# A change to a kernel

A Trainium2 kernel in raw Bass. Each change is traced through the code before it is run; then its result is given, and at the end why.

## The inputs

The reference program's inputs, by name, type and shape:

~~~text
L0_attn_u: float32 [8, 512, 128]
L0_attn_dt: float32 [64]
L0_attn_A: float32 [64]
L0_attn_Bmat: float32 [128, 64]
L0_attn_C: float32 [64, 128]
L0_attn_D: float32 [128]
L0_attn_norm_w: float32 [128]
L0_ffn_w_red: float32 [128, 16]
L0_ffn_wg: float32 [8, 16]
L0_ffn_W1: float32 [8, 128, 256]
L0_ffn_b1: float32 [8, 256]
L0_ffn_W2: float32 [8, 256, 128]
L0_ffn_b2: float32 [8, 128]
L0_c: float32 [8, 128]
L0_wmod: float32 [128, 768]
L1_attn_Wq: float32 [1024, 128]
L1_attn_Wk: float32 [1024, 128]
L1_attn_Wv: float32 [1024, 128]
L1_attn_Wlr: float32 [32, 128]
L1_attn_Wbeta: float32 [32, 128]
L1_attn_Wo: float32 [128, 1024]
L1_attn_W_in_init: float32 [1, 64, 16, 64]
L1_attn_W_out_init: float32 [1, 64, 16, 64]
L1_ffn_Wg: float32 [128, 8]
L1_ffn_W1: float32 [8, 128, 512]
L1_ffn_b1: float32 [8, 512]
L1_ffn_W2: float32 [8, 512, 128]
L1_ffn_b2: float32 [8, 128]
L1_c: float32 [8, 128]
L1_wmod: float32 [128, 768]
~~~

## The kernel

This version passes the check below. Parts that the changes do not touch are left out, as marked.

~~~python
from contextlib import ExitStack
import concourse.bass as bass
from concourse import mybir
ALU = mybir.AluOpType
ACT = mybir.ActivationFunctionType
AX_X = mybir.AxisListType.X
F32 = mybir.dt.float32
BF16 = mybir.dt.bfloat16
I32 = mybir.dt.int32
ds = bass.ds
P = 128
B, L, C = 8, 512, 128
BP = B // 2
CH = 64
NC = L // CH
T = BP * NC
TU = T - BP
TZ = TU + BP // 2
W8 = NC * C
S = 64
E = 8
F0 = 256
F1 = 512
CAP = 256
H, D = 16, 64
HP = H // 2
HD = H * D
# ... lines 28 to 34 stand in the diff
class Chain:
    def __init__(self, eng, sem):
        self.eng, self.sem, self.base, self.k = eng, sem, 0, 0
    def link(self, ins):
        ins.then_inc(self.sem, 1)
        self.k += 1
        self.eng.wait_ge(self.sem, self.base + self.k)
    def enter(self, i, per):
        self.outer, self.per = self.base + self.k, per
        self.base, self.k = self.outer + i * per, 0
    def step(self):
        assert self.k == self.per, (self.k, self.per)
        self.base, self.k = self.outer, 0
# ... lines 48 to 50 left out
        self.base = self.outer + n * self.per
def program(nc, A):
    ctx = ExitStack()
    with ctx:
        def sb(name, shape, dt=F32):
            return ctx.enter_context(nc.sbuf_tensor(name, shape, dt))
        def sem(name):
            return ctx.enter_context(nc.semaphore(name))
        x_sb = sb("x_sb", [P, T * C])
        mod = [sb(f"mod{l}", [P, BP * 6 * C]) for l in range(2)]
        ident = sb("ident", [P, P])
        ones_f = sb("ones_f", [P, P])
        hT = sb("hT", [P, (T + 1) * P])
        w_qkv = sb("w_qkv", [P, 3 * HD])
        w_o = sb("w_o", [P, HP * C])
        small = sb("small", [P, 512])
        masks = sb("masks", [P, 5 * P], BF16)
        before, before_own, all_ones, own_ones, first_half = (masks[:, n * P:(n + 1) * P] for n in range(5))
        pair_no = sb("pair_no", [P, 2 * T], BF16)
        iota_b = sb("iota_b", [P, 8 * P], BF16)
# ... lines 71 to 76 stand in the diff
            v = arena[:, at:at + n]
            return v if dt is F32 else v.bitcast(dt)
        sums, var, rstd = small[:, 0:T], small[:, 32:32 + T], small[:, 64:64 + T]
        ln_eps, rms_eps = small[:, 96:97], small[:, 97:98]
        dt2, a2, dts, decay = (small[:, 98 + n:99 + n] for n in range(4))
        dt_terms = small[:, 102:106]
        mod_cols = [small[:, 448 + 32 * l:480 + 32 * l] for l in range(2)]
        psum = ctx.enter_context(nc.psum_tensor("psum", [P, 4096], F32))
        ps = [psum[:, 1024 * i:1024 * (i + 1)] for i in (0, 2, 1, 3)]
        xn = [[view(2048 * k + 1024 * u, W8) for u in range(2)] for k in range(2)]
        h_rows = [view(4096 + 1024 * u, W8) for u in range(2)]
        sq = view(6144, W8)
# ... lines 89 to 116 left out
        route = sb("route", [P, 1024])
        mx, m2, slot_f, tile_f, row_f, score, e_sum, n_tiles, t_end, t_start = (route[:, 32 * n:32 * n + 32] for n in range(10))
        wk, pos, e_of, keep = (route[:, 320 + 64 * n:384 + 64 * n] for n in range(4))
        id_f = route[:, 576:656]
        ids_i = route[:, 656:696].bitcast(I32)
        t_exp_i = route[:, 696:736].bitcast(I32)
        slot_i = route[:, 736:800].bitcast(I32)
        tile_i = route[:, 800:832].bitcast(I32)
        t_exp_f = route[:, 864:904]
        b1c = route[:, 848:864]
        wg1 = route[:, 992:1000]
        w1s = view(24064, E * F1)
        w2s = view(19840, E * F1)
        b1t, b2b = view(14336, E * 4), view(14400, E * C)
        pick1, sh1, pr1, sh2 = view(15488, 256), view(15744, 256), view(16000, 256), view(17536, 256)
        oh1, up_to = view(16256, 256, BF16), view(16512, 256, BF16)
        numbers, rhs1 = view(17024, 512, BF16), view(18752, 1024, BF16)
# ... lines 134 to 147 stand in the diff
        hq = view(6144, T * P)
        qk = [view(2048 * u, 2048) for u in range(2)]
        th = [view(4096 + 1024 * u, 1024) for u in range(2)]
        vT = [view(6144 + 1024 * u, 1024) for u in range(2)]
# ... lines 152 to 168 left out
        phase_end, passed = sem("phase_end"), sem("passed")
        x_in = [sem(f"x_in{bp}") for bp in range(BP)]
        c_in, dt_in, a0_in = sem("c_in"), sem("dt_in"), sem("a0_in")
        wm_in = [sem(f"wm_in{l}") for l in range(2)]
        fr_measured, fr_var, fr_std, fr_rates, fr_normed, fr_normed_too, fr_turned, fr_hT = (
            [sem(f"fr_{n}{k}") for k in range(2)] for n in ("measured", "var", "std", "rates", "normed", "normed_too", "turned", "hT"))
        fr_back, fr_rows = sem("fr_back"), sem("fr_rows")
        consts_made, dve_step, pool_step = sem("consts_made"), sem("dve_step"), sem("pool_step")
        cond_tanh, cond_spread = sem("cond_tanh"), sem("cond_spread")
        mod_mm, mod_out, cols_set = sem("mod_mm"), sem("mod_out"), sem("cols_set")
        h_ready = sem("h_ready")
# ... lines 180 to 182 left out
        a0_exp, a0_par, a0_sq, a0_up, a0_rms, a0_rec, a0_scaled, a0_scan, a0_spread, a0_y, a0_gates, a0_shifted, a0_added = (
            sem("a0_" + n) for n in ("exp", "par", "sq", "up", "rms", "rec", "scaled", "scan", "spread", "y", "gates", "shifted", "added"))
        a1_w, wlb_in = sem("a1_w"), sem("wlb_in")
        group_taken, group_measured, group_var, group_std, group_rated, group_normed, group_turned, group_hT, group_tok, group_tanh, group_summed, group_rates = (
            sem("group_" + n) for n in ("taken", "measured", "var", "std", "rated", "normed", "turned", "hT", "tok", "tanh", "summed", "rates"))
        own_set, group_scored, group_gated = sem("own_set"), sem("group_scored"), sem("group_gated")
        pe_z, pe_a, pe_vt, pe_kt, pe_pv, pe_pq, pe_pk, pe_pt, pe_ow, pe_wt, pe_gout, pe_y, pe_gin = (
            sem("pe_" + n) for n in ("z", "a", "vt", "kt", "pv", "pq", "pk", "pt", "ow", "wt", "gout", "y", "gin"))
        w_set, eye_set = sem("w_set"), sem("eye_set")
        z_maxed, z_added, mean_step, am_done = (sem(n) for n in ("z_maxed", "z_added", "mean_step", "am_done"))
        z_centered, z_summed, pk_norm, pq_norm, silu_q, silu_k, g_done, wout_new, y_scaled, win_new = (
            sem(n) for n in ("z_centered", "z_summed", "pk_norm", "pq_norm", "silu_q", "silu_k", "g_done", "wout_new", "y_scaled", "win_new"))
        z_exp, vT_out, tanh_q, tanh_k, vtok_out, ktok_out, ptok_out, oT_out, woutT_out = (
            sem(n) for n in ("z_exp", "vT_out", "tanh_q", "tanh_k", "vtok_out", "ktok_out", "ptok_out", "oT_out", "woutT_out"))
        v_scaled, k_scaled, wout_dec, win_dec, x_added = (sem(n) for n in ("v_scaled", "k_scaled", "wout_dec", "win_dec", "x_added"))
        h_stored = [sem(f"h_stored{u}") for u in range(2)]
        lg_mm, lg_out, ex_done, oh_done, cnt_done, rhs_ready, ids_mm, gw = (
# ... lines 200 to 207 stand in the diff
        x_turned, xg_ready, h_mm, hb_ready, hg_ready, w1_chosen, o_mm, o_ready = (
            sem("ex_" + n) for n in ("x_turned", "xg_ready", "h_mm", "hb_ready", "hg_ready", "w1_chosen", "o_mm", "o_ready"))
        o_stored = [sem(f"o_stored{u}") for u in range(2)]
        back_in = [sem(f"back_in{u}") for u in range(2)]
# ... lines 212 to 220 stand in the diff
        def mod_of(l, bp, j):
            return mod[l][:, ds(bp * (6 * C) + j * C, C)]
        def over_tiles(ap, n=NC):
            return ap.unsqueeze(1).to_broadcast([P, n, C])
# ... lines 225 to 227 left out
        def after(eng, sem, n):
            if n > 0:
                eng.wait_ge(sem, n)
# ... lines 231 to 247 left out
        def group_tiles(c):
            x3 = x_sb[:, :].rearrange("p (b t c) -> p b t c", b=BP, t=NC)[:, :, c, :]
            return back[c % 2].rearrange("p (b c) -> p b c", c=C), x3, mod[0][:, :].rearrange("p (b j c) -> p b j c", j=6, c=C)[:, :, GB, :]
        def second_rows(c):
            rows = hT[:, 0:T * P].rearrange("p (b t c) -> p b t c", b=BP, t=NC)[:, :, c, :]
            m = mod[1][:, :].rearrange("p (b j c) -> p b j c", j=6, c=C)
            return rows, m[:, :, CB, :], m[:, :, SB, :]
        def hot_of(hot, t):
            return hot[:, t // 8 * (8 * P):(t // 8 + 1) * (8 * P)].rearrange("p (s t) -> p t s", t=8)[:, t % 8, :]
# ... lines 257 to 262 left out
        def _(sp):
            col = lambda v: v.rearrange("(a b) -> a b", b=1)
            row = lambda v: v.rearrange("(a b) -> a b", a=1)
            def load_x(bp):
                for be in range(2):
                    sp.dma_start(x_sb[be * CH:(be + 1) * CH, bp * W8:(bp + 1) * W8].rearrange("p (t c) -> p t c", c=C),
                                 A["L0_attn_u"][2 * bp + be].rearrange("(t p) c -> p t c", p=CH)).then_inc(x_in[bp], 16)
            load_x(0)
            for l in range(2):
                sp.dma_start(ct[:, 8 * l:8 * l + 8], A[f"L{l}_cT"]).then_inc(c_in, 16)
            for be in range(2):
                half = slice(be * S, be * S + S)
                sp.dma_start(dt2[half], col(A["L0_attn_dt"])).then_inc(dt_in, 16)
                sp.dma_start(a2[half], col(A["L0_attn_A"])).then_inc(dt_in, 16)
            sp.dma_start(wm[0], A["L0_wmod"]).then_inc(wm_in[0], 16)
            load_x(1)
            sp.dma_start(bmat, A["L0_attn_Bmat"]).then_inc(a0_in, 16)
            sp.dma_start(normw, col(A["L0_attn_norm_w"])).then_inc(a0_in, 16)
            for be in range(2):
                sp.dma_start(cmat[be * S:be * S + S], A["L0_attn_C"]).then_inc(a0_in, 16)
            sp.dma_start(d_bc, row(A["L0_attn_D"]).to_broadcast([P, C])).then_inc(a0_in, 16)
            load_x(2)
            sp.dma_start(wg_s[0:E, :], A["L0_ffn_wg"]).then_inc(gw, 16)
            sp.dma_start(wred_t[0:16, :], A["L0_ffn_w_redT"]).then_inc(gw, 16)
            load_x(3)
            sp.dma_start(wm[1], A["L1_wmod"]).then_inc(wm_in[1], 16)
            sp.dma_start(w1a.rearrange("c (e f) -> c e f", e=E), A["L0_ffn_W1"].rearrange("e c f -> c e f")).then_inc(f0_w, 16)
            sp.dma_start(w2a.rearrange("r (e j c) -> r e j c", e=E, j=2),
                         A["L0_ffn_W2"].rearrange("e (j r) c -> r e j c", r=P)).then_inc(f0_w, 16)
            sp.dma_start(b1c, A["L0_b1_cols"]).then_inc(f0_w, 16)
            sp.dma_start(b2a, A["L0_ffn_b2"].rearrange("(a e) f -> a (e f)", a=1).to_broadcast([P, E * C])).then_inc(f0_w, 16)
            for n, w in enumerate(("Wq", "Wk", "Wv")):
                sp.dma_start(w_qkv[:, n * HD:(n + 1) * HD], A[f"L1_attn_{w}T"]).then_inc(a1_w, 16)
# ... lines 296 to 300 left out
            def load_w_in(bp):
                for be in range(2):
                    half = slice(be * 512, be * 512 + 512)
                    for r in range(2):
                        sp.dma_start(w_in[bp][r * D:(r + 1) * D, half].rearrange("d (p c) -> d p c", c=D),
                                     A["W_inT"].rearrange("(p r) d c -> r d p c", r=2)[r]).then_inc(w_set, 16)
# ... lines 307 to 319 left out
            for bp in range(BP):
                sp.wait_ge(fr_rows, bp + 1)
                sp.dma_start(h_dram[0][bp * NC * P:(bp + 1) * NC * P, :].rearrange("(t p) c -> p t c", p=P),
                             h_rows[bp % 2].rearrange("p (t c) -> p t c", c=C)).then_inc(h_stored[bp % 2], 16)
# ... lines 324 to 327 left out
            sp.dma_start(w_lb[:, 0:32], A["L1_attn_WlrT"]).then_inc(wlb_in, 16)
            sp.dma_start(w_lb[:, 32:64], A["L1_rate_cols"]).then_inc(wlb_in, 16)
            load_w_in(3)
            load_w_out(3)
            def store_group(g, u, t0, t1):
                sp.wait_ge(o_ready, g * GRP + t1 + 1)
# ... lines 334 to 338 left out
            store_group(TILES0 // GRP - 2, 0, 0, GRP)
            for t in range(0, GRP, 2):
                store_group(TILES0 // GRP - 1, 1, t, t + 2)
            for u in range(2):
# ... lines 343 to 358 stand in the diff
            sp.dma_start(w1s.rearrange("c (e f) -> c e f", e=E), A["L1_ffn_W1"].rearrange("e c f -> c e f")).then_inc(f1_b, 16)
# ... lines 360 to 379 stand in the diff
            chain.link(pool.memset(ident[:, :], 0.0))
            chain.link(pool.memset(ones_f[:, :], 1.0))
            chain.link(pool.memset(ln_eps, LN_EPS))
            chain.link(pool.memset(rms_eps, RMS_EPS))
            chain.link(pool.memset(hT[:, T * P:(T + 1) * P], 0.0))
            chain.link(pool.affine_select(out=ident[:, :], in_=ident[:, :], compare_op=ALU.not_equal, fill=1.0, base=0,
                               pattern=[[-1, P]], channel_multiplier=1))
            chain.link(pool.memset(masks[:, :], 1.0))
            chain.link(pool.memset(part_no, 0.0))
            chain.link(pool.affine_select(out=masks[:, 0:2 * P].rearrange("q (k p) -> q k p", k=2), in_=masks[:, 0:2 * P].rearrange("q (k p) -> q k p", k=2),
                               compare_op=ALU.is_gt, fill=0.0, base=0, pattern=[[0, 2], [1, P]], channel_multiplier=-1))
            chain.link(pool.memset(before_own[0:CH, CH:P], 0.0))
            chain.link(pool.memset(own_ones[0:CH, CH:P], 0.0))
            chain.link(pool.memset(own_ones[CH:P, 0:CH], 0.0))
            chain.link(pool.memset(first_half[CH:P, :], 0.0))
            chain.link(pool.memset(first_half[0:CH, 0:CH], 0.0))
            imprecise = dict(allow_small_or_imprecise_dtypes=True)
            chain.link(pool.iota(iota_b[:, :], pattern=[[1, P], [0, 8]], base=0, channel_multiplier=0, **imprecise))
# ... lines 398 to 404 stand in the diff
            chain.link(pool.memset(batch_bit[CH:P], 1.0))
            pool.sem_inc(consts_made, 1)
            for u in range(2):
                chain.link(pool.memset(xs[u], 0.0))
                pool.sem_inc(o_stored[u], 16)
            pool.sem_inc(consts_made, 1)
            def add_d(bp):
                pool.wait_ge(a0_gates, 2)
                pool.wait_ge(fr_normed[0], bp + 1)
                pool.wait_ge(fr_normed_too[0], bp + 1)
                pool.tensor_tensor(tiles(x_sb, bp), tiles(x_sb, bp), over_tiles(d_gated[bp]), ALU.add).then_inc(a0_shifted, 1)
            def norm_too(k, bp):
                pool.wait_ge(fr_rates[k], bp + 1)
# ... lines 418 to 422 left out
                last.then_inc(fr_normed_too[k], 1)
# ... lines 424 to 444 left out
            def rows_of(table, n):
                return bass.IndirectOffsetOnAxis(ap=table[:, n:n + 1], axis=0)
            def gather_back(n):
# ... lines 448 to 450 left out
                pool.indirect_dma_start(back[c % 2][:, bp * C:(bp + 1) * C], None, o_dram[:, :], rows_of(slot_i, bp * NC + c),
                                        bounds_check=TILES0 * P - 1, oob_is_err=False).then_inc(back_in[c % 2], 16)
            pool.wait_ge(tokens_set, BP + 1)
            for u in range(2):
                pool.wait_ge(h_stored[u], 32)
            for g in range(TILES0 // GRP):
# ... lines 457 to 460 left out
                for t in range(GRP):
                    pool.indirect_dma_start(gx[g % 4][:, t * C:(t + 1) * C], None, h_dram[0][:, :], rows_of(ids_i, g * GRP + t),
                                            bounds_check=B * L - 1, oob_is_err=False).then_inc(gathered[u], 16)
# ... lines 464 to 470 left out
            def decay(w, k, t, done):
                w4 = w[t % BP].rearrange("r (b p c) -> r b p c", b=2, c=D)
                d4 = wd[:, tile_of(t) * 32:tile_of(t) * 32 + 32].rearrange("r (b k p) -> r k b p", b=2, k=2)[:, k]
                pool.tensor_tensor(w4, w4, d4.unsqueeze(3).to_broadcast([P, 2, HP, D]), ALU.mult).then_inc(done, 1)
# ... lines 475 to 494 left out
            def normalise_p(t, k, done):
# ... lines 496 to 502 left out
                pool.tensor_tensor(z4, z4, r3.unsqueeze(3).to_broadcast([P, 8, 2, CH]), ALU.mult).then_inc(done, 1)
# ... lines 504 to 506 left out
            def add_y(t):
                pool.wait_ge(y_scaled, t + 1)
                x = x_sb[:, tile_of(t) * C:(tile_of(t) + 1) * C]
                pool.tensor_tensor(x, x, y_gated, ALU.add).then_inc(x_added, 1)
# ... lines 511 to 519 left out
            def second_scale(c):
                rows, scale, shift = second_rows(c)
                pool.wait_ge(n2_normed, BP + c + 1)
                pool.tensor_tensor(rows, rows, scale, ALU.mult).then_inc(n2_scaled, 1)
            def second_shift(c):
                rows, scale, shift = second_rows(c)
                pool.wait_ge(n2_scaled, BP + c + 1)
                pool.tensor_tensor(rows, rows, shift, ALU.add).then_inc(h_ready, 1)
# ... lines 528 to 566 left out
            second_shift(NC - 3)
            add_y(TU + 1)
            add_y(TU + 2)
            second_scale(NC - 2)
            add_y(TU + 3)
# ... lines 572 to 578 stand in the diff
                for t in range(2):
                    pool.indirect_dma_start(gx1[e][:, t * C:(t + 1) * C], None, h_dram[1][:, :], rows_of(ids_i, e + E * t),
# ... lines 581 to 593 stand in the diff
                    fetch_rows(e + AHEAD)
            finish(pool, 3)
        @block.scalar
        def _(act):
            act.wait_ge(c_in, 32)
            act.activation(cth, ct, ACT.Tanh, scale=0.5).then_inc(cond_tanh, 1)
            act.wait_ge(dt_in, 64)
            act.activation(dt_terms[:, 0:1], dt2, ACT.Exp, scale=-1.0).then_inc(a0_exp, 1)
            act.wait_ge(a0_par, 1)
            act.activation(decay, dt_terms[:, 3:4], ACT.Exp, scale=-1.0).then_inc(a0_exp, 1)
            act.wait_ge(consts_made, 1)
            def root(k, bp):
                a, b = bp * NC, (bp + 1) * NC
                act.wait_ge(fr_var[k], bp + 1)
                act.activation(rstd[:, a:b], var[:, a:b], ACT.Sqrt, bias=ln_eps, scale=1.0 / C).then_inc(fr_std[k], 1)
            def norm(k, bp):
                act.wait_ge(fr_rates[k], bp + 1)
                after(act, fr_turned[k], bp - 1)
                for t in range(ACT_TILES):
                    n = bp * NC + t
                    last = act.activation(xn[k][bp % 2][:, t * C:(t + 1) * C], x_sb[:, n * C:(n + 1) * C], ACT.Identity,
                                          scale=rstd[:, n:n + 1], bias=sums[:, n:n + 1])
                last.then_inc(fr_normed[k], 1)
            def columns_out(l):
                act.wait_ge(mod_mm, 1 + (2 * BP + 1) * l)
                act.activation(mod_cols[l], ps[1][:, 0:32], ACT.Copy).then_inc(mod_out, 1)
# ... lines 620 to 623 left out
            def first_hT(bp):
                act.wait_ge(cols_set, 1)
                act.wait_ge(fr_turned[0], bp + 1)
                for be in range(2):
                    b = 2 * bp + be
                    last = act.activation(hT[:, bp * W8 + be * L:bp * W8 + (be + 1) * L], ps[bp % 2][:, be * L:(be + 1) * L], ACT.Identity,
                                          scale=mod_cols[0][:, b:b + 1], bias=mod_cols[0][:, B + b:B + b + 1])
                last.then_inc(fr_hT[0], 1)
            def squares(bp):
                after(act, a0_up, bp)
                for be in range(2):
                    b = 2 * bp + be
                    last = act.activation(sq[:, be * L:(be + 1) * L], ps[bp % 2][:, be * L:(be + 1) * L], ACT.Square,
                                          scale=mod_cols[0][:, b:b + 1], bias=mod_cols[0][:, B + b:B + b + 1])
                last.then_inc(a0_sq, 1)
            def rms_and_up(bp):
                act.wait_ge(a0_up, bp + 1)
                after(act, a0_scan, bp - 1)
                act.activation(rms[bp % 2], ps[2][:, L:2 * L], ACT.Sqrt, bias=rms_eps, scale=1.0 / C).then_inc(a0_rms, 1)
                act.activation(ups[bp % 2], ps[2][:, 0:L], ACT.Copy).then_inc(a0_rms, 1)
# ... lines 644 to 652 left out
            def second_hT(bp):
                act.wait_ge(fr_turned[1], bp + 1)
                for be in range(2):
                    b = 2 * bp + be
                    last = act.activation(hT[:, bp * W8:(bp + 1) * W8].rearrange("c (t e n) -> c e t n", e=2, n=CH)[:, be],
                                          ps[3 if bp == BP - 1 else 0][:, be * L:(be + 1) * L].rearrange("c (t n) -> c t n", n=CH), ACT.Identity,
                                          scale=mod_cols[0][:, 2 * B + b:2 * B + b + 1], bias=mod_cols[0][:, 3 * B + b:3 * B + b + 1])
# ... lines 660 to 719 left out
            def gelu(g, u):
                of = experts_of(act, g)
                for t, e in enumerate(of):
                    if t % 2 == 0:
                        act.wait_ge(h_mm, g * GRP + t + 2)
                    for j in range(2):
                        at = (2 * t + j) * P
# ... lines 727 to 738 left out
            def second_norm(c):
# ... lines 740 to 744 left out
                for bp in range(BP):
                    t = bp * NC + c
                    last = act.activation(hT[:, t * P:(t + 1) * P], x_sb[:, t * C:(t + 1) * C], ACT.Identity,
                                          scale=n2_rstd[c % 2][:, bp:bp + 1], bias=n2_bias[c % 2][:, bp:bp + 1])
# ... lines 749 to 756 left out
            def group_norm(c):
                act.wait_ge(group_rated, c + 1)
                act.wait_ge(group_turned, c - 1 + BP)
                for bp in range(BP):
                    t = bp * NC + c
                    last = act.activation(group_x[:, bp * C:(bp + 1) * C], x_sb[:, t * C:(t + 1) * C], ACT.Identity,
                                          scale=group_rstd[:, bp:bp + 1], bias=group_bias[:, bp:bp + 1])
                last.then_inc(group_normed, 1)
            def group_hT_out(c):
                act.wait_ge(group_turned, c + BP)
                for b in range(B):
                    bp, be = divmod(b, 2)
                    at = (bp * NC + c) * P + be * CH
                    last = act.activation(hT[:, at:at + CH], ps[1][:, 512 + b * CH:512 + (b + 1) * CH], ACT.Identity,
                                          scale=mod_cols[1][:, b:b + 1], bias=mod_cols[1][:, B + b:B + b + 1])
# ... lines 772 to 817 left out
            def first_norm(bp):
                return act.activation(group_x[:, bp * C:(bp + 1) * C], x_sb[:, bp * W8:bp * W8 + C], ACT.Identity,
                                      scale=group_rstd[:, bp:bp + 1], bias=group_bias[:, bp:bp + 1])
            def first_hT_of(bp):
                for be in range(2):
                    b = 2 * bp + be
                    last = act.activation(hT[:, bp * W8 + be * CH:bp * W8 + (be + 1) * CH], first_out(bp)[:, be * CH:(be + 1) * CH], ACT.Identity,
                                          scale=mod_cols[1][:, b:b + 1], bias=mod_cols[1][:, B + b:B + b + 1])
# ... lines 826 to 842 left out
            def group_score(c):
                act.wait_ge(back_in[c % 2], c // 2 * 64 + 64)
                for bp in range(BP):
                    rows = back[c % 2][:, bp * C:(bp + 1) * C]
# ... lines 847 to 901 left out
            second_norm(NC - 1)
            second_out(NC - 2)
            second_out(NC - 1)
            act.activation(junk, ln_eps, ACT.Exp)
# ... lines 906 to 920 stand in the diff
                act.wait_ge(h_mm, e + (TILES0 + 1))
                for j in range(4):
                    last = act.activation(hg1[e % 2][:, j * 256:(j + 1) * 256], ps[1 + e % 2][:, j * 256:(j + 1) * 256],
                                          ACT.Gelu_apprx_tanh, bias=b1t[:, e * 4 + j:e * 4 + j + 1])
# ... lines 925 to 927 left out
        def _(dve):
            chain = Chain(dve, dve_step)
            def measure(k, bp):
# ... lines 931 to 937 left out
                last.then_inc(fr_measured[k], 1)
                dve.wait_ge(fr_measured[k], bp + 1)
# ... lines 940 to 946 left out
            def rates(k, bp):
# ... lines 948 to 950 left out
                dve.scalar_tensor_tensor(sums[:, a:b], sums[:, a:b], -0.5, rstd[:, a:b], ALU.mult, ALU.mult).then_inc(fr_rates[k], 1)
# ... lines 952 to 1044 left out
            te = lambda ap: ap.rearrange("p (t e) -> p t e", e=E)
            over_e = lambda ap: ap.unsqueeze(2).to_broadcast([P, ap.shape[1], E])
# ... lines 1047 to 1342 left out
            def choose(lg, c0, c1):
# ... lines 1344 to 1358 left out
                chain.link(dve.tensor_reduce(per(m2), part(sh2), AX_X, ALU.max))
                return dve.tensor_tensor(hot(1), part(sh2), wide(m2), ALU.is_equal)
            def sum_up(c):
                at = lambda ap, c: ap.rearrange("p (k c r) -> p k c r", k=2, c=NC)[:, :, c, :]
                if c == 0:
                    return dve.tensor_copy(at(up_to, 0), at(oh1, 0))
                return dve.tensor_tensor(at(up_to, c), at(up_to, c - 1), at(oh1, c), ALU.add)
            dve.wait_ge(lg_mm, 2)
            chain.link(choose(ps[1][:, L:L + T * E], 0, NC // 2))
            for c in range(NC // 2 - 1):
# ... lines 1369 to 1374 stand in the diff
            for c in range(NC // 2, NC - 1):
                chain.link(sum_up(c))
            sum_up(NC - 1).then_inc(rhs_ready, 1)
            over_e2 = lambda ap, n: ap.unsqueeze(1).to_broadcast([P, n, ap.shape[1]])
            et = lambda ap: ap.rearrange("p (e t) -> p e t", t=2 * T)
            by_e = oh1.rearrange("p (t e) -> p e t", e=E)
            dve.tensor_tensor(et(numbers[:, 0:512]), by_e, over_e2(pair_no[:, :], E), ALU.mult)
            chain.link(dve.tensor_scalar(et(numbers[:, 512:1024]), by_e, part_no, None, ALU.mult))
            dve.wait_ge(ex_done, 2)
            chain.link(dve.tensor_reduce(e_sum, te(pr1), AX_X, ALU.add))
# ... lines 1385 to 1387 left out
            dve.tensor_tensor(wk[:, T:2 * T], wk[:, 0:T], tile_f, ALU.mult).then_inc(wk_set, 1)
# ... lines 1389 to 1397 left out
            dve.tensor_scalar(first, pos, float(P), None, ALU.is_lt)
            chain.link(dve.tensor_scalar(beyond, pos, float(P), None, ALU.is_ge))
            dve.scalar_tensor_tensor(rows_b[:, :], beyond, -float(P), pos, ALU.mult, ALU.add)
            chain.link(dve.scalar_tensor_tensor(second, pos, float(CAP), beyond, ALU.is_lt, ALU.mult))
# ... lines 1402 to 1404 left out
            last.then_inc(rhs_ready, 1)
            for n in range(2 * T // 8):
                slots_hot(pos_hot, n)
            dve.wait_ge(ids_mm, 2)
# ... lines 1409 to 1448 stand in the diff
            def keep_warm(n, out):
                for _ in range(n):
                    pe.matmul(out, ident[:, :], ident[:, :], start=True, stop=True)
            def rows_half(r):
                return slice(r * CH, r * CH + CH)
            def columns(l):
                pe.wait_ge(wm_in[l], 16)
                pe.wait_ge(cond_spread, l + 1)
                for k, j in enumerate((CA, SA, CB, SB)):
                    mm = pe.matmul(ps[1][:, k * B:(k + 1) * B], wm[l][:, j * C:(j + 1) * C],
                                   st[l].rearrange("k (b n) -> k b n", n=CH)[:, :, 0], start=True, stop=True)
# ... lines 1460 to 1465 left out
            def turn_rows(k, bp, out):
                pe.wait_ge(fr_normed[k], bp + 1)
                pe.wait_ge(fr_normed_too[k], bp + 1)
# ... lines 1469 to 1489 left out
            def back_rows(bp):
                pe.wait_ge(fr_hT[1], bp + 1)
                after(pe, fr_rows, bp)
                for t in range(NC):
                    at = (bp * NC + t) * P
# ... lines 1495 to 1611 left out
            def group_tokens(c):
                pe.wait_ge(group_hT, c + 2)
                for bp in range(BP):
                    at = (bp * NC + c) * P
# ... lines 1616 to 1627 left out
            def project(t, j, bank, done, upper=None):
                at = tile_of(t) * P
# ... lines 1630 to 1659 left out
            def states_turn(t):
                for j in range(4):
                    for be in range(2):
                        for q in range(2):
                            at = (be * 8 + 2 * j) * D
                            mm = pe.transpose(ps[2][:, col((q, 2), (j, 4), (be, 2))], w_out[t % BP][half(q), at:at + P], eye[half(q), :])
                mm.then_inc(pe_wt, 1)
            def states_q(t):
                z, k = z_step(t)
                for j, e, be, r, q, p, s in pairs(range(4)):
                    at = s * 256 + be * D if t < TU else k * 1024 + (4 * r + j) * 128 + be * D
# ... lines 1671 to 1716 left out
            def last_logits(t):
                pe.wait_ge(win_new, t - 3)
                z, k = z_step(t)
                for j, e, be, r, q, p, s in pairs(range(4)):
                    at = k * 1024 + p * P + be * D
# ... lines 1722 to 1729 left out
            def second_turn(c):
# ... lines 1731 to 1733 left out
                for bp in range(BP):
                    at = (bp * NC + c) * P
# ... lines 1736 to 1908 left out
            mm.then_inc(ids_mm, 1)
            g0 = TILES0 // GRP
            def turn_slots(e):
                pe.wait_ge(slots_in[e % AHEAD], e // AHEAD * 32 + 32)
                for t in range(2):
                    mm = pe.transpose(ps[0][:, t * P:(t + 1) * P], gx1[e][:, t * C:(t + 1) * C], ident[:, :])
                mm.then_inc(x_turned, 1)
            def slots_first(e):
                pe.wait_ge(xg_ready, e + (g0 + 1))
                for j in range(4):
                    mm = pe.matmul(ps[1 + e % 2][:, j * 256:(j + 1) * 256], w1s[:, e * F1 + j * P:e * F1 + (j + 1) * P], xg1,
                                   start=True, stop=True)
                mm.then_inc(h_mm, 1)
            def slots_second(e):
                u = e % 2
# ... lines 1924 to 1957 stand in the diff
       "L1_ffn_Wg", "L1_ffn_W1", "L1_ffn_b1", "L1_ffn_W2", "L1_ffn_b2", "L1_wmod"]
def layouts(inputs):
    import numpy as np
    a = {n: np.ascontiguousarray(inputs[n]) for n in INS}
# ... lines 1962 to 1970 left out
    a["L0_b1_cols"] = t(np.asarray(inputs["L0_ffn_b1"]).reshape(E, F0 // P, P), 2, 0, 1).reshape(P, -1)
    a["L1_b1_cols"] = t(np.asarray(inputs["L1_ffn_b1"]).reshape(E, F1 // P, P), 2, 0, 1).reshape(P, -1)
# ... lines 1973 to 1975 left out
def kernel(**inputs):
    import numpy as np
    import concourse.bacc as bacc
    from concourse.bass_utils import run_bass_kernel_spmd
    nc = bacc.Bacc("TRN2", target_bir_lowering=False, num_devices=1)
# ... lines 1981 to 1987 stand in the diff
~~~

## The check

Each version is built for the chip and then run in the instruction-level simulator with its race detector on. The run must end, and the outputs must be finite and agree with the reference within bounds. A version can fail by a data race, a semaphore race, a deadlock, NaN or inf, wrong values, a read of memory that it has not written, or a refusal by the build. The simulator fills memory that was never written with NaN and refuses most reads of bytes that still belong to an earlier tile. The race detector takes semaphore waits and drains, with what follows from them, as order. Queue order serves between TensorE's matmuls and transposes, except in the row-tile case below; on another engine it does not order a compute instruction's write after an earlier compute instruction's read, whatever the distance. It also counts as data races, when nothing orders them, two engines on one PSUM bank and 32-partition quadrant, reads included; two matmuls from different row tiles of one tiling mode into one bank and quadrant; and two Pool instructions in which different Q7 cores both read or both write the same 16 partitions, the cores being counted from each operand's start partition. A wait on an engine's compute instruction covers its earlier compute instructions. Most reads of SBUF or PSUM bytes last written under another tensor's name are refused, padding included.

## Change 1, to the kernel above

~~~diff
--- before.py
+++ after.py
@@ -28,7 +28,7 @@
 TILES0 = T + E
 GRP = 4
 ACT_TILES = 5
-AHEAD = 6
+AHEAD = 5
 LN_EPS, RMS_EPS = 1e-5, 1e-6
 BASE_LR, BASE_WD = 0.001, 0.9
 SA, CA, GA, SB, CB, GB = range(6)
@@ -71,6 +71,7 @@
         rows_b = sb("rows_b", [P, 2 * T], BF16)
         consts = sb("consts", [P, 128])
         iota_t, first_w, edges, tile_no = (consts[:, a:b] for a, b in ((0, 40), (40, 48), (56, 88), (88, 120)))
+        batch_from = consts[:, 48:48 + B]
         part_no, batch_bit = consts[:, 120:121], consts[:, 121:122]
         arena = sb("arena", [P, 31744])
         def view(at, n, dt=F32):
@@ -134,14 +135,17 @@
         rk1, scr1, cap1 = view(17792, 256), view(18048, 512), view(16768, E)
         first, second = view(16784, 32, BF16), view(16816, 32, BF16)
         pos_hot = view(0, T * P, BF16)
-        gx1, o1_st = ([view(2048 * k + 256 * e, 2 * C) for e in range(E)] for k in range(2))
+        gx1, o1_st = ([view(at + 256 * e, 2 * C) for e in range(E)] for at in (8192, 2048))
         xg1 = view(5120, 2 * C)
         hg1 = [view(5632 + 1024 * u, 4 * 2 * C) for u in range(2)]
-        back1 = view(0, 2 * BP * W8)
-        weights = [view(at, W8) for at in (8192, 9216, 10240, 11264, 12288, 13312, 28160, 29184)]
+        weight_rhs = view(10240, 6 * T * E, BF16)
+        gate_rows, slot_w, slot_wT, slot_mask = (view(11776 + 128 * n, P) for n in range(4))
+        gate_tables = view(12288, 2 * E * C)
+        weight_parts, part_w, weight_rest = view(28160, 3 * T, BF16), view(28256, 6 * T, BF16), view(28448, 2 * T)
+        of_tile = view(16784, 2 * T, BF16)
+        table_mask = route[:, 1000:1000 + 2 * E]
         h_dram = [nc.dram_tensor(f"h_rows{f}", (B * L, C), F32, kind="Internal").ap() for f in range(2)]
         o_dram = nc.dram_tensor("o_rows", (TILES0 * P, C), F32, kind="Internal").ap()
-        y_dram = nc.dram_tensor("y_rows", (P + 2 * B * L, C), F32, kind="Internal").ap()
         group_stats, group_mv, group_rstd, group_bias = (small[:, a:b] for a, b in ((0, 24), (24, 32), (32, 36), (36, 40)))
         n2_stats, n2_mv, n2_rstd, n2_bias = ([route[:, 904 + 40 * u + a:904 + 40 * u + b] for u in range(2)]
                                              for a, b in ((0, 24), (24, 32), (32, 36), (36, 40)))
@@ -200,8 +204,8 @@
             sem(n) for n in ("lg_mm", "lg_out", "ex_done", "oh_done", "cnt_done", "rhs_ready", "ids_mm", "gw"))
         f0_w, f1_b = sem("f0_w"), sem("f1_b")
         slots_in = [sem(f"slots_in{e}") for e in range(AHEAD)]
-        y_zeroed, y_sum, weights_made, x_final = (
-            sem(n) for n in ("y_zeroed", "y_sum", "weights_made", "x_final"))
+        x_stored, slot_weighed, slot_turned, tables_made, gates_in = (
+            sem(n) for n in ("x_stored", "slot_weighed", "slot_turned", "tables_made", "gates_in"))
         y_scattered = [sem(f"y_scattered{u}") for u in range(2)]
         y_in = [sem(f"y_in{bp}") for bp in range(BP)]
         gathered = [sem(f"gathered{u}") for u in range(2)]
@@ -212,9 +216,6 @@
         hot_made = sem("hot_made")
         ids_set, wk_set = fr_var[0], fr_std[0]
         tokens_set, experts_set = fr_rows, fr_hT[0]
-        out_sem = sem("out_sem")
-        y_half = [(y_in[0], 16), (fr_measured[0], BP + 16), (y_in[1], 16), (fr_rates[0], BP + 16),
-                  (y_in[2], 16), (fr_normed[0], BP + 16), (y_in[3], 16), (fr_normed_too[0], BP + 16)]
         block = ctx.enter_context(nc.Block())
         def tiles(ap, i, n=NC):
             return ap[:, ds(i * (n * C), n * C)].rearrange("p (t c) -> p t c", c=C)
@@ -343,16 +344,19 @@
                 sp.wait_ge(o_stored[u], 16 * (TILES0 // GRP // 2) + 16 + 16 * u)
             finish(sp, 2)
             sp.dma_start(wg1, A["L1_ffn_Wg"]).then_inc(gw, 16)
-            sp.wait_ge(x_added, 1)
-            for n in range(2 * BP):
-                r0 = P + n * NC * P
-                sp.dma_start(y_dram[r0:r0 + NC * P, :].rearrange("(t p) c -> p t c", p=P),
-                             hT[:, T * P:(T + 1) * P].unsqueeze(1).to_broadcast([P, NC, C])).then_inc(y_zeroed, 16)
+            def by_chunk(rows, h, c):
+                return rows.rearrange("(b h t q) c -> h q b t c", b=BP, h=2, q=CH)[h][:, :, c, :]
             def store_rows(c):
                 sp.wait_ge(h_ready, c + 1)
-                sp.dma_start(h_dram[1].rearrange("(b t p) c -> p b t c", b=BP, p=P)[:, :, c, :], second_rows(c)[0]).then_inc(h_stored[0], 16)
+                for h in range(2):
+                    sp.dma_start(by_chunk(h_dram[1], h, c), second_rows(c)[0][h * CH:(h + 1) * CH]).then_inc(h_stored[0], 16)
+            def store_x(c):
+                for h in range(2):
+                    sp.dma_start(by_chunk(A["out"][P:, :], h, c), group_tiles(c)[1][h * CH:(h + 1) * CH]).then_inc(x_stored, 16)
             for c in range(NC - 1):
                 store_rows(c)
+                store_x(c)
+            sp.dma_start(A["out"][0:P, :], x_sb[:, 0:C]).then_inc(x_stored, 16)
             sp.wait_ge(x_added, T)
             sp.dma_start(b1t, A["L1_b1_cols"]).then_inc(f1_b, 16)
             sp.dma_start(b2b, A["L1_ffn_b2"].rearrange("(a e) f -> a (e f)", a=1).to_broadcast([P, E * C])).then_inc(f1_b, 16)
@@ -360,20 +364,15 @@
             store_rows(NC - 1)
             sp.dma_start(w2s.rearrange("r (e j c) -> r e j c", e=E, j=4),
                          A["L1_ffn_W2"].rearrange("e (j r) c -> r e j c", r=P)).then_inc(f1_b, 16)
+            store_x(NC - 1)
+            sp.wait_ge(wk_set, BP + 1)
+            for b in range(B):
+                at = b % 2 * CH
+                sp.dma_start(gate_rows[b:P:B, :], mod_of(1, b // 2, GB)[at:at + 2 * E]).then_inc(gates_in, 16)
+            sp.wait_ge(x_stored, 32 * NC + 16)
             for u in range(2):
                 sp.wait_ge(y_scattered[u], 16 * E)
-            for n in range(2 * BP):
-                sp.dma_start(back1[:, n // 2 * 2 * W8:(n // 2 + 1) * 2 * W8].rearrange("p (k h x) -> p k h x", k=2, h=2)[:, :, n % 2, :],
-                             y_dram[P:, :].rearrange("(p k n t) c -> p k n (t c)", k=2, n=2 * BP, t=NC // 2)[:, :, n, :]
-                             ).then_inc(y_half[n][0], 16)
-            for n in range(2 * BP):
-                sp.wait_ge(x_final, n + 1)
-                for be in range(2):
-                    sp.dma_start(A["out"][n // 2 * 2 + be].rearrange("(h t p) c -> h p t c", h=2, p=CH)[n % 2],
-                                 x_sb[be * CH:(be + 1) * CH, n * (W8 // 2):(n + 1) * (W8 // 2)].rearrange("p (t c) -> p t c", c=C)
-                                 ).then_inc(out_sem, 16)
             finish(sp, 3)
-            sp.wait_ge(out_sem, 32 * B)
         @block.gpsimd
         def _(pool):
             chain = Chain(pool, pool_step)
@@ -398,7 +397,10 @@
             chain.link(pool.iota(iota_t, pattern=[[1, 40]], base=0, channel_multiplier=0, **imprecise))
             chain.link(pool.iota(first_w, pattern=[[-1, E]], base=E, channel_multiplier=0, **imprecise))
             chain.link(pool.iota(edges, pattern=[[P, T]], base=0, channel_multiplier=0, **imprecise))
-            chain.link(pool.iota(pair_no[:, :], pattern=[[T, 2], [1, NC], [NC, BP]], base=P, channel_multiplier=0, **imprecise))
+            for h in range(2):
+                chain.link(pool.iota(pair_no[h * CH:(h + 1) * CH, :], pattern=[[0, 2], [1, NC], [2 * NC, BP]], base=P + (NC - 1) * h,
+                                     channel_multiplier=0, **imprecise))
+            chain.link(pool.iota(batch_from, pattern=[[L, B]], base=P * CH, channel_multiplier=0, **imprecise))
             chain.link(pool.iota(tile_no, pattern=[[1, T]], base=0, channel_multiplier=0, **imprecise))
             chain.link(pool.iota(part_no, pattern=[[0, 1]], base=0, channel_multiplier=1, **imprecise))
             chain.link(pool.memset(batch_bit[0:CH], 0.0))
@@ -572,7 +574,7 @@
             second_shift(NC - 2)
             second_scale(NC - 1)
             second_shift(NC - 1)
-            pool.wait_ge(h_stored[0], 32 + 16 * NC)
+            pool.wait_ge(h_stored[0], 32 + 32 * NC)
             pool.wait_ge(ids_set, BP + 1)
             def fetch_rows(e):
                 apart(pool)
@@ -581,13 +583,15 @@
                                             bounds_check=B * L - 1, oob_is_err=False).then_inc(slots_in[e % AHEAD], 16)
             def scatter_rows(e):
                 pool.wait_ge(o_ready, TILES0 + 1 + e + 1)
+                if e > 0:
+                    pool.wait_ge(y_scattered[(e - 1) % 2], 32 * ((e - 1) // 2 + 1))
                 apart(pool)
                 for t in range(2):
-                    pool.indirect_dma_start(y_dram[:, :], rows_of(ids_i, e + (2 * E + E * t)), o1_st[e][:, t * C:(t + 1) * C], None,
-                                            bounds_check=P + 2 * B * L - 1, oob_is_err=False).then_inc(y_scattered[e % 2], 16)
+                    pool.indirect_dma_start(A["out"][:, :], rows_of(ids_i, e + (2 * E + E * t)), o1_st[e][:, t * C:(t + 1) * C], None,
+                                            bounds_check=P + B * L - 1, oob_is_err=False, compute_op=ALU.add).then_inc(y_scattered[e % 2], 16)
             for e in range(AHEAD):
                 fetch_rows(e)
-            pool.wait_ge(y_zeroed, 32 * BP)
+            pool.wait_ge(x_stored, 32 * NC + 16)
             for e in range(E):
                 scatter_rows(e)
                 if e + AHEAD < E:
@@ -906,15 +910,13 @@
             act.wait_ge(oh_done, 2)
             act.activation(pr1, sh1, ACT.Exp)
             act.activation(tile_f, tile_f, ACT.Exp).then_inc(ex_done, 1)
-            def make_weights(n):
-                k, bp = divmod(n, BP)
-                for t in range(NC):
-                    at = k * T + t * BP + bp
-                    last = act.activation(weights[n][:, t * P:(t + 1) * P], ident[:, :], ACT.Copy, scale=wk[:, at:at + 1])
-                last.then_inc(weights_made, 1)
             act.wait_ge(wk_set, BP + 1)
-            for n in range(2 * BP):
-                make_weights(n)
+            act.wait_ge(gates_in, 16 * B)
+            for e in range(E):
+                for j in range(2):
+                    r = j * E + e
+                    last = act.activation(gate_tables[:, (2 * e + j) * C:(2 * e + j + 1) * C], gate_rows, ACT.Copy, scale=table_mask[:, r:r + 1])
+                last.then_inc(tables_made, 1)
             g0 = TILES0 // GRP
             act.wait_ge(f1_b, 64)
             for e in range(E):
@@ -1369,6 +1371,7 @@
                 chain.link(sum_up(c))
             sum_up(NC // 2 - 1).then_inc(rhs_ready, 1)
             dve.wait_ge(rhs_ready, 3)
+            chain.link(dve.tensor_reduce(table_mask, ident.rearrange("p (r b) -> p r b", b=B), AX_X, ALU.add))
             dve.wait_ge(lg_mm, 3)
             choose(ps[0][:, 0:T * E], NC // 2, NC).then_inc(oh_done, 1)
             dve.wait_ge(oh_done, 2)
@@ -1409,40 +1412,60 @@
             id3 = id_f[:, 0:32].rearrange("p (j m) -> p j m", j=2)
             found = ps[0][:, 0:32].rearrange("p (j m) -> p j m", j=2)
             pair3, in3 = id3[:, :, 0:E], id3[:, :, E:2 * E]
-            off3, row3 = (id_f[:, 32 + 16 * n:48 + 16 * n].rearrange("p (j e) -> p j e", j=2) for n in range(2))
+            slot_row, slot_weight = id_f[:, 48:48 + 2 * E], id_f[:, 64:64 + 2 * E]
+            row3 = slot_row.rearrange("p (j e) -> p j e", j=2)
             chain.link(dve.tensor_copy(id3, found))
-            dve.tensor_scalar(off3, pair3, float(P + T), -float(B * L), ALU.is_ge, ALU.mult)
-            chain.link(dve.scalar_tensor_tensor(row3, pair3, float(P), in3, ALU.mult, ALU.add))
-            chain.link(dve.scalar_tensor_tensor(row3, row3, -float(P * P), off3, ALU.add, ALU.add))
-            dve.tensor_scalar(ids_i[:, 0:2 * E].rearrange("p (j e) -> p j e", j=2), row3, 0.0, None, ALU.max).then_inc(ids_set, 1)
-            dve.wait_ge(ids_set, BP + 1)
-            chain.link(dve.scalar_tensor_tensor(row3, in3, float(2 * T), pair3, ALU.mult, ALU.add))
-            chain.link(dve.tensor_scalar(off3, row3, 0.0, part_no, ALU.is_equal, ALU.mult))
-            chain.link(dve.tensor_tensor(ids_i[:, 2 * E:4 * E].rearrange("p (j e) -> p j e", j=2), off3, row3, ALU.add))
+            chain.link(dve.scalar_tensor_tensor(row3, pair3, float(CH), in3, ALU.mult, ALU.add))
+            dve.tensor_scalar(ids_i[:, 0:2 * E], slot_row, -float(P * CH), 0.0, ALU.add, ALU.max).then_inc(ids_set, 1)
+            dve.tensor_scalar(ids_i[:, 2 * E:4 * E], slot_row, float(P - P * CH), part_no, ALU.add, ALU.max).then_inc(ids_set, 1)
+            def weights_by_slot():
+                parts = weight_parts.rearrange("p (m t) -> p m t", m=3)
+                chain.link(dve.tensor_copy(parts[:, 0], wk[:, :]))
+                chain.link(dve.tensor_tensor(weight_rest, wk[:, :], parts[:, 0], ALU.subtract))
+                chain.link(dve.tensor_copy(parts[:, 1], weight_rest))
+                chain.link(dve.tensor_tensor(weight_rest, weight_rest, parts[:, 1], ALU.subtract))
+                chain.link(dve.tensor_copy(parts[:, 2], weight_rest))
+                chain.link(dve.tensor_tensor(part_w.rearrange("p (m j t) -> p m j t", m=3, j=2),
+                                             parts.unsqueeze(2).to_broadcast([P, 3, 2, 2 * T]),
+                                             of_tile.rearrange("p (j t) -> p j t", j=2).unsqueeze(1).to_broadcast([P, 3, 2, 2 * T]), ALU.mult))
+                for n in range(6):
+                    last = dve.tensor_tensor(te(weight_rhs[:, n * 2 * T * E:(n + 1) * 2 * T * E]), te(oh1),
+                                             over_e(part_w[:, n * 2 * T:(n + 1) * 2 * T]), ALU.mult)
+                last.then_inc(rhs_ready, 1)
+            def batch_of_slot():
+                by_b = lambda ap: ap.rearrange("p (r b) -> p r b", b=B)
+                chain.link(dve.tensor_tensor(by_b(slot_w), slot_row.unsqueeze(2).to_broadcast([P, 2 * E, B]),
+                                             batch_from.unsqueeze(1).to_broadcast([P, 2 * E, B]), ALU.subtract))
+                chain.link(dve.tensor_scalar(slot_mask, slot_w, 0.0, None, ALU.is_ge))
+                chain.link(dve.scalar_tensor_tensor(slot_w, slot_w, float(L), slot_mask, ALU.is_lt, ALU.mult))
+                dve.wait_ge(ids_mm, 3)
+                chain.link(dve.tensor_reduce(slot_weight, ps[0][:, 512:512 + 6 * E].rearrange("p (m r) -> p r m", m=3), AX_X, ALU.add))
+                dve.tensor_tensor(by_b(slot_w), by_b(slot_w), slot_weight.unsqueeze(2).to_broadcast([P, 2 * E, B]),
+                                  ALU.mult).then_inc(slot_weighed, 1)
+            def slot_weights_turned():
+                dve.wait_ge(slot_turned, 1)
+                dve.tensor_copy(slot_wT, ps[0][:, 640:640 + P]).then_inc(slot_weighed, 1)
             def slot_rows_out(e):
                 dve.wait_ge(x_turned, e + (TILES0 // GRP + 1))
                 dve.tensor_copy(xg1, ps[0][:, 0:2 * C]).then_inc(xg_ready, 1)
             def results_out(e):
                 u = e % 2
                 dve.wait_ge(o_mm, e + (TILES0 + 1))
-                dve.tensor_tensor(o1_st[e].rearrange("p (t c) -> p t c", c=C),
-                                  ps[3][:, u * 512:u * 512 + 2 * C].rearrange("p (t c) -> p t c", c=C),
-                                  over_tiles(b2b[:, e * C:(e + 1) * C], 2), ALU.add).then_inc(o_ready, 1)
+                chain.link(dve.tensor_tensor(o1_st[e].rearrange("p (t c) -> p t c", c=C),
+                                             ps[3][:, u * 512:u * 512 + 2 * C].rearrange("p (t c) -> p t c", c=C),
+                                             over_tiles(b2b[:, e * C:(e + 1) * C], 2), ALU.add))
+                dve.tensor_tensor(o1_st[e], o1_st[e], ps[0][:, 512 + u * 256:768 + u * 256], ALU.mult).then_inc(o_ready, 1)
+            weights_by_slot()
             dve.wait_ge(f1_b, 64)
             slot_rows_out(0)
-            for e in range(1, E):
+            batch_of_slot()
+            slot_rows_out(1)
+            slot_weights_turned()
+            for e in range(2, E):
                 slot_rows_out(e)
-                if e >= 2:
-                    results_out(e - 2)
+                results_out(e - 2)
             results_out(E - 2)
             results_out(E - 1)
-            for n in range(2 * BP):
-                bp, h = n // 2, n % 2
-                y3 = tiles(back1, 4 * bp + h, 4)
-                dve.wait_ge(y_sum, n + 1)
-                chain.link(dve.tensor_tensor(y3, ps[bp][:, h * 512:(h + 1) * 512].rearrange("p (t c) -> p t c", c=C),
-                                             over_tiles(mod[1][:, (bp * 6 + GB) * C:(bp * 6 + GB + 1) * C], 4), ALU.mult))
-                dve.tensor_tensor(tiles(x_sb, n, 4), tiles(x_sb, n, 4), y3, ALU.add).then_inc(x_final, 1)
             finish(dve, 3)
         @block.tensor
         def _(pe):
@@ -1924,34 +1947,41 @@
                 pe.wait_ge(hg_ready, e + (2 * g0 + 1))
                 if e >= 2:
                     pe.wait_ge(o_ready, TILES0 + 1 + e - 1)
+                pe.wait_ge(slot_weighed, 2)
+                pe.wait_ge(tables_made, e + 1)
+                pe.matmul(ps[0][:, 512 + u * 256:768 + u * 256], slot_wT, gate_tables[:, e * 2 * C:(e + 1) * 2 * C], start=True, stop=True)
                 for t in range(2):
                     for j in range(4):
                         mm = pe.matmul(ps[3][:, u * 512 + t * C:u * 512 + (t + 1) * C],
                                        hg1[u][:, j * 256 + t * P:j * 256 + (t + 1) * P],
                                        w2s[:, e * F1 + j * C:e * F1 + (j + 1) * C], start=(j == 0), stop=(j == 3))
                 mm.then_inc(o_mm, 1)
-            keep_warm(10, ps[2][:, 0:P])
+            def weights_of_slots():
+                pe.wait_ge(rhs_ready, 6)
+                for t in range(2 * T):
+                    mm = pe.matmul(ps[0][:, 512:512 + 6 * E], hot_of(pos_hot, t),
+                                   weight_rhs.rearrange("p (n t e) -> p n t e", n=6, e=E)[:, :, t, :],
+                                   start=(t == 0), stop=(t == 2 * T - 1))
+                mm.then_inc(ids_mm, 1)
+            def turn_weights():
+                pe.wait_ge(slot_weighed, 1)
+                pe.transpose(ps[0][:, 640:640 + P], slot_w, ident[:, :]).then_inc(slot_turned, 1)
+            keep_warm(12, ps[2][:, 0:P])
             pe.wait_ge(f1_b, 64)
             turn_slots(0)
             slots_first(0)
+            weights_of_slots()
             turn_slots(1)
-            for e in range(1, E):
+            slots_first(1)
+            turn_weights()
+            turn_slots(2)
+            slots_second(0)
+            for e in range(2, E):
                 slots_first(e)
                 if e + 1 < E:
                     turn_slots(e + 1)
                 slots_second(e - 1)
             slots_second(E - 1)
-            keep_warm(48, ps[0][:, 0:P])
-            pe.wait_ge(weights_made, 2 * BP)
-            for n in range(2 * BP):
-                bp = n // 2
-                pe.wait_ge(*y_half[n])
-                for t in range(n % 2 * 4, n % 2 * 4 + 4):
-                    for k in range(2):
-                        at = (2 * bp + k) * W8 + t * C
-                        mm = pe.matmul(ps[bp][:, t * C:(t + 1) * C], weights[k * BP + bp][:, t * P:(t + 1) * P], back1[:, at:at + C],
-                                       start=(k == 0), stop=(k == 1))
-                mm.then_inc(y_sum, 1)
             finish(pe, 3)
 INS = ["L0_attn_u", "L0_attn_dt", "L0_attn_A", "L0_attn_Bmat", "L0_attn_C", "L0_attn_D", "L0_attn_norm_w",
        "L0_ffn_wg", "L0_ffn_W1", "L0_ffn_W2", "L0_ffn_b2", "L0_wmod",
@@ -1981,7 +2011,7 @@
     arrays = layouts(inputs)
     A = {n: nc.dram_tensor(f"in_{n}", a.shape, mybir.dt.from_np(a.dtype), kind="ExternalInput").ap()
          for n, a in arrays.items()}
-    A["out"] = nc.dram_tensor("out_x", (B, L, C), F32, kind="ExternalOutput").ap()
+    A["out"] = nc.dram_tensor("out_x", (P + B * L, C), F32, kind="ExternalOutput").ap()
     program(nc, A)
     r = run_bass_kernel_spmd(nc, [{f"in_{n}": a for n, a in arrays.items()}], core_ids=[0])
-    return r.results[0]["out_x"]
+    return r.results[0]["out_x"][P:].reshape(B, L, C)
~~~

### Trace

1. The diff, hunk by hunk.
- `AHEAD` 6 to 5: five `slots_in` semaphores.
- `batch_from` = `consts[:, 48:56]`.
- `gx1` moves to 8192; new views `weight_rhs`, `gate_rows`, `slot_w`, `slot_wT`, `slot_mask`, `gate_tables`, `weight_parts`, `part_w`, `weight_rest`, `of_tile`; `table_mask` = `route[:, 1000:1016]`; `y_dram` goes.
- New semaphores `x_stored`, `slot_weighed`, `slot_turned`, `tables_made`, `gates_in`; `out_sem` and `y_half` go.
- SP: rows stored by halves, x stored to `out`, eight `gate_rows` DMAs.
- Pool: new `pair_no`, `batch_from`; `h_stored[0]` wait raised; scatters accumulate into `out`.
- ACT: `gate_tables` replace `make_weights`.
- DVE: `table_mask`, new ids, `weights_by_slot`, `batch_of_slot`, a multiply in `results_out`.
- PE: `weights_of_slots`, `turn_weights` and a gate matmul, all in `ps[0][:, 512:1024]`.
- Host: `out` becomes (P + B*L, C).

2. View units. `pos_hot = view(0, T * P, BF16)` takes 4096 fp32 words, so 8192 bf16, which matches `hot_of` for t up to 63. `weight_rhs` takes 1536 words, 10240..11776, and six blocks of 512 bf16 fill it. `gate_rows` to `slot_mask` take 11776..12288, `gate_tables` 12288..14336, ending where `b1t` starts. `weight_parts` 28160..28256, `part_w` ..28448, `weight_rest` ..28512, all above `w1s` (24064..28160). `of_tile` (16784..16848) covers `first` then `second`, written by DVE under the name `arena`. `gx1` 8192..10240 is now clear of `pos_hot`, which `weights_of_slots` still reads.

3. Can `store_x(c)` read x before the last `add_y`? SP waits `h_ready >= c + 1`, raised by Pool's `second_shift(c)`. In the printed tail `second_shift(NC - 3)` precedes `add_y(TU + 1..3)` and `second_shift(NC - 2)` follows them. Which tile each step touches is set by `tile_of`, which is left out. `second_shift(c)` follows the norm of chunk c, read from `x_sb`. `store_x(NC - 1)` follows `x_added >= T`.

4. Semaphore counts on the DMA side. `h_stored[0]`: 32 earlier plus 8 × 2 × 16 = 288 = `32 + 32 * NC`. `x_stored`: 16 DMAs plus one = 272 = `32 * NC + 16`. `gates_in`: 128 = `16 * B`. Each of these waits is for the full total. `slots_in` with AHEAD 5: e = 5, 6, 7 reuse semaphores 0, 1, 2 and wait 64. `fetch_rows(5)` comes after `scatter_rows(0)`, which follows `o_ready`, so after PE's wait for 32 on `slots_in[0]`. `y_scattered`: e = 1 waits 32 on [0], e = 2 waits 32 on [1], e = 7 waits 128 on [0]; the accumulating experts are serial, and totals are 128 = `16 * E`.

5. `ids_set` now gets two increments:
`dve.tensor_scalar(ids_i[:, 0:2 * E], ...).then_inc(ids_set, 1)` and the same on `ids_i[:, 2 * E:4 * E]`. Pool still waits only `ids_set >= BP + 1`. Both come from DVE in order, so value 5 is the first write. The second write reaches `scatter_rows` through `o_ready`, a later DVE instruction, which covers earlier ones. Both read `slot_row` after its `chain.link`.

6. Scatter indices. For a real slot, row = pair × 64 + part − 8192 + 128. With `pair_no` = 128 + 7h + c + 16bp and partition p = 64h + q: (7h + c + 16bp) × 64 + 64h + q = 1024bp + 512h + 64c + q, which is the `by_chunk` row. Empty slots take `max(..., part_no)`, rows 0..127, unique within a DMA. The two DMAs t = 0 and 1 of one `scatter_rows(e)` have no wait between them, and empty slots at one partition in both would accumulate onto the same row p. An expert with under 128 tokens has such partitions; with 8192 token choices over 8 experts and `CAP` 256, full slots are likely. This is data dependent, a possible race only. Pair and part numbers stay under 256, exact in bf16.

7. PSUM layout. `ps = [... for i in (0, 2, 1, 3)]` gives `ps[0]` = columns 0..1023, banks 0 and 1. All new accesses at `ps[0][:, 512:1024]` are bank 1, all 128 partitions. `turn_slots` and `slot_rows_out` use bank 0.

8. Bank 1, the opening. PE's `weights_of_slots` writes 512..560 after `rhs_ready >= 6` and raises `ids_mm` to 3; DVE's reduce waits for 3. `turn_weights` waits `slot_weighed >= 1`, a DVE instruction later than the reduce. `slot_weights_turned` waits `slot_turned`, and the gate matmul of `slots_second(0)` waits `slot_weighed >= 2`. These four hand-overs are closed by waits. The value 6 depends on increments in left-out lines.

9. Bank 1, the expert loop. The gate matmul writes `ps[0][:, 512 + u * 256:768 + u * 256]`: 512..768 for u = 0, 768..1024 for u = 1. Both halves lie in bank 1. `results_out(e)` reads the same range on DVE. For `ps[3]` the halves are `u * 512` apart, separate banks, so the old wait two experts back sufficed there. Does anything keep the gate matmul of expert e + 1 from DVE's read of expert e? The Trainium skill, page "PSUM — Partial Sum Buffer", states that two engines on one bank and quadrant collide even at disjoint columns.

10. The first trips by hand.
PE: `slots_second(0)` (`o_mm` reaches TILES0 + 1), `slots_first(2)`, `turn_slots(3)`, `slots_second(1)`, `slots_first(3)`, ...
DVE: `slot_rows_out(2)`, `results_out(0)`, `slot_rows_out(3)`, `results_out(1)`, ...
`results_out(0)` waits `o_mm` for `slots_second(0)` only, then reads bank 1 at 512..768. Waits on PE up to the gate matmul of `slots_second(1)`:
- `xg_ready >= 2 + g0 + 1`: `slot_rows_out(2)`, which precedes `results_out(0)` on DVE.
- `slots_in[3]`: `fetch_rows(3)`, issued before any scatter.
- `hg_ready` for e = 1: ACT's gelu after `slots_first(1)`, with no DVE result involved.
- `if e >= 2: pe.wait_ge(o_ready, ...)`: skipped for e = 1.
- `slot_weighed`, `tables_made`: earlier work.
None follows `results_out(0)`. In the other direction DVE waits for nothing from `slots_second(1)` before that read. PE's write at 768..1024 and DVE's read at 512..768 are unordered in bank 1.

11. Later trips. For e = 2 the wait is `o_ready >= TILES0 + 2`, which is `results_out(0)`; `results_out(1)` is not covered. `slots_first(3)` waits `slot_rows_out(3)`, also before `results_out(1)`. At e = 7 the wait covers `results_out(5)` while `results_out(6)` reads the other half. The conflict repeats on every trip.

12. Remaining places. `table_mask` reduces `ident` to 16 columns, 1 where p // 8 = r; ACT reads it after `wk_set`, a later DVE instruction. `gate_rows[b:P:B, :]` puts a partition step of 8 in dim 0 of a DMA; the eight DMAs cover all 128 partitions. Whether the builder accepts that step, the Trainium skill does not say. Accumulation is issued from GpSimd, the legal queue. `results_out`'s multiply has one PSUM input. `weights_of_slots` is bf16 × bf16 with 48 output columns. DVE's `weights_by_slot` waits only on its own chain, so no cycle with PE appears.

13. Weighing. The bank 1 conflict of steps 10 and 11 has no ordering wait on any schedule and is met at `slots_second(1)` against `results_out(0)`. The duplicate empty-slot rows of step 6 are only possible and are of the same kind. A refusal of the stepped-partition DMA is not shown by the printed lines. The forecast is a data race, as a PSUM bank conflict between TensorE and VectorE.

Verdict before the run: it fails with a data race (chance of passing: 4 in 100).

### Result

The version failed with a data race.

~~~text
PsumBankConflict: PSUM bank conflict (core 0): DVE READ(psum) and the earlier PE WRITE(psum) both use PSUM bank 1, partitions 0-31, and nothing orders them: the earlier instruction is PE instruction #8375 and engine DVE is only synchronized with PE instructions through #8368.
Prior Instruction I-15685 :  PE Matmult wait:S[tables_made]>=2 out=[dt.float32@psum_set+768:[[4096, 128], [1, 256]]] in=[dt.float32@arena_set+12544:[[31744, 128], [1, 256]], dt.float32@arena_set+12032:[[31744, 128], [1, 128]]] start_tensor_calc=True stop_tensor_calc=True tile_size=(128, 128) tile_position=(0, 0) 
Current Instruction I-5727 : DVE TensorTensor wait:S[dve_step]>=162 out=[dt.float32@arena_set+2048:[[31744, 128], [1, 256]]] in=[dt.float32@arena_set+2048:[[31744, 128], [1, 256]], dt.float32@psum_set+512:[[4096, 128], [1, 256]]] op=AluOpType.mult  update:S[ex_o_ready]++1
~~~

## Trying a fix

Steps 9 to 11 found this fault. PE #8375 is the gate matmul of `slots_second(1)` at column 768; the DVE read at 512 is `results_out(0)`. Both use bank 1, while DVE's waits reach only #8368. A repair can part consecutive experts' gates by bank, as `ps[3]` parts their products.

~~~diff
--- before.py
+++ after.py
@@ -1455,5 +1455,5 @@
                                              ps[3][:, u * 512:u * 512 + 2 * C].rearrange("p (t c) -> p t c", c=C),
                                              over_tiles(b2b[:, e * C:(e + 1) * C], 2), ALU.add))
-                dve.tensor_tensor(o1_st[e], o1_st[e], ps[0][:, 512 + u * 256:768 + u * 256], ALU.mult).then_inc(o_ready, 1)
+                dve.tensor_tensor(o1_st[e], o1_st[e], ps[3][:, u * 512 + 2 * C:u * 512 + 4 * C], ALU.mult).then_inc(o_ready, 1)
             weights_by_slot()
             dve.wait_ge(f1_b, 64)
@@ -1950,5 +1950,5 @@
                 pe.wait_ge(slot_weighed, 2)
                 pe.wait_ge(tables_made, e + 1)
-                pe.matmul(ps[0][:, 512 + u * 256:768 + u * 256], slot_wT, gate_tables[:, e * 2 * C:(e + 1) * 2 * C], start=True, stop=True)
+                pe.matmul(ps[3][:, u * 512 + 2 * C:u * 512 + 4 * C], slot_wT, gate_tables[:, e * 2 * C:(e + 1) * 2 * C], start=True, stop=True)
                 for t in range(2):
                     for j in range(4):
~~~

The gates take the free columns 256..511 of each half of `ps[3]`, banks 6 and 7. The `o_ready` wait two experts back precedes the gate matmul and follows both DVE reads of that bank. Later `start=True` matmuls clear written-bits there but keep data, as the two products already do. What remains is a hidden second fault: the accumulating scatters of step 6, or the values of the new gate path. A pass is the likelier outcome. Chance of passing: 80 in 100.

The patched version passed the check.

The run confirms that no unordered access to one bank remains on its schedule; the patched version was not run on a chip. The patch cures the fault: the hand-overs by `o_mm` and `o_ready` now cover both users of each bank, with no wait added. It gives up no overlap or part of the change. Parting the gates by bank was not the only repair: a wait of each gate matmul for the previous expert's `o_ready` would also have ordered the pair. The two scatters of one `scatter_rows(e)`, whose empty slots can share a row, still have no wait between them.

## Why change 1 failed

The deciding rule is in the Trainium skill, page "PSUM — Partial Sum Buffer": two engines on one bank and quadrant collide even at disjoint columns. Before the change `slots_second` wrote only to `ps[3]`, whose halves lie `u * 512` apart, in banks 6 and 7, so there the wait two experts back sufficed.

On a chip (not run), an overlap in time would raise `PSUM_COLLISION`, and that page says colliding readers mostly get wrong data.

The trace in hindsight. Steps 9 and 10 decided it. Step 10's "with no DVE result involved" is too wide: `slots_first(1)` waits for DVE's `slot_rows_out(1)` through `xg_ready`. That copy precedes `results_out(0)` on DVE, so it does not order the pair.

Resting on left-out lines, among others: step 3 (`tile_of`), step 8 (the value 6 of `rhs_ready`), step 10 (the increment of `hg_ready`). Step 6's "full slots are likely" was a guess about data.

Settled: the build accepts `gate_rows[b:P:B, :]` (step 12), since the version ran. The possible second race, two unordered scatters onto empty-slot rows 0..127 (step 6), stands unchanged in the patched version and was not reported there. Inputs with an expert under 128 tokens may not have been run, and the host drops those rows.

To carry over. When a change adds a double-buffered PSUM region that two engines use, turn both halves into bank numbers (512 fp32 columns each). A wait two trips back protects the pair by itself only if the halves lie in different banks or quadrants; otherwise the write must also be ordered against the previous trip's read.
